# A change to a kernel

A Trainium2 kernel in raw Bass. Each change is traced through the code before it is run; then its result is given, and at the end why.

## The inputs

From the reference program:

~~~python
kernel_name = 'mk_xattn_ffn_d2_seqx_r4_b40b0f'
~~~

The reference program's inputs, by name, type and shape:

~~~text
x: float32 [2, 1024, 256]
ctx_1024: float32 [2, 77, 256]
mask_BxS2_bf1: bool [2, 77]
L0_xattn_Wq: float32 [256, 256]
L0_xattn_bq: float32 [256]
L0_xattn_Wk: float32 [256, 256]
L0_xattn_bk: float32 [256]
L0_xattn_Wv: float32 [256, 256]
L0_xattn_bv: float32 [256]
L0_xattn_Wo: float32 [256, 256]
L0_xattn_bo: float32 [256]
L0_xattn_rk_table: float32 [257, 16]
L0_xattn_rv_table: float32 [257, 16]
L0_ffn_router_weight: float32 [8, 256]
L0_ffn_router_bias: float32 [8]
L0_ffn_gate_up_proj: float32 [8, 256, 1024]
L0_ffn_gate_up_bias: float32 [8, 1024]
L0_ffn_down_proj: float32 [8, 512, 256]
L0_ffn_down_bias: float32 [8, 256]
L1_xattn_ln_x_g: float32 [256]
L1_xattn_ln_x_b: float32 [256]
L1_xattn_ln_l_g: float32 [256]
L1_xattn_ln_l_b: float32 [256]
L1_xattn_qn_g: float32 [64]
L1_xattn_kn_g: float32 [64]
L1_xattn_Wq: float32 [256, 1024]
L1_xattn_Wkv: float32 [256, 2048]
L1_xattn_Wout: float32 [1024, 256]
L1_xattn_bout: float32 [256]
L1_ffn_Wg: float32 [256, 8]
L1_ffn_W1: float32 [8, 256, 1024]
L1_ffn_b1: float32 [8, 1024]
L1_ffn_W2: float32 [8, 1024, 256]
L1_ffn_b2: float32 [8, 256]
~~~

## The kernel

This version passes the check below. Parts that the changes do not touch are left out, as marked.

~~~python
from contextlib import ExitStack, contextmanager
import concourse.bass as bass
from concourse import mybir
import numpy as np
F32 = mybir.dt.float32
F32R = mybir.dt.float32r
BF16 = mybir.dt.bfloat16
I32 = mybir.dt.int32
U32 = mybir.dt.uint32
U8 = mybir.dt.uint8
ALU = mybir.AluOpType
ACT = mybir.ActivationFunctionType
AX = mybir.AxisListType
P = 128
BATCH, SEQ, E = 2, 1024, 256
CTX = 77
# ... lines 17 to 41 left out
KT_TILES = SEQ // P + 1
# ... lines 43 to 136 left out
def layer0_attention(nc, I, xres, ident):
    with phase(nc) as ctx:
# ... lines 139 to 154 left out
        with ExitStack() as c2:
            sb2 = lambda n, s, d=F32: c2.enter_context(nc.sbuf_tensor(f"a0p_{n}", s, d))
# ... lines 157 to 188 left out
            step, bias_ready, tails = sem2("step"), sem2("bias_ready"), sem2("tails")
# ... lines 190 to 274 left out
        for n, t in enumerate(near_tiles):
# ... lines 276 to 292 left out
        py = ctx.enter_context(nc.psum_tensor("a0_py", [P, BANK], F32))
# ... lines 294 to 300 left out
        step = sem("step")
        DHEADS = 2
        DGROUPS = H0 // DHEADS
        def rounds(t):
# ... lines 305 to 309 left out
            return [r for i, k in enumerate(keys) for r in (k, band[2 * i], band[2 * i + 1])]
        ROUNDS = [(i, r, blocks) for i, t in enumerate(value_order) for r, blocks in enumerate(rounds(t))]
        until = [min(TILES, soft_order.index(t) + 2) if t in far_tiles else TILES for t in value_order[1:]] + [TILES]
        ahead = [list(range(until[i - 1] if i else 1, until[i])) for i in range(TILES)]
        assert max(map(len, ahead)) == 2
        prob_slot = {t: i % 3 for i, t in enumerate(far_tiles)}
        round_ends = {value_order[i]: n + 1 for n, (i, r, _) in enumerate(ROUNDS)}
# ... lines 317 to 330 left out
        def _(sp):
# ... lines 332 to 338 left out
            for n, t in enumerate(near_tiles):
                sp.wait_ge(p_done, soft_order.index(t) + 1)
                sheared = bass.AP(prob_d, n * P * BAND * H0 + (P - 1) * H0, [[(BAND - 1) * H0, P], [1, CTX * H0]])
                sp.dma_start(sheared, near_prob[:, n].rearrange("p j h -> p (j h)")).then_inc(p_stored, 16)
            for n, t in enumerate(near_tiles):
# ... lines 344 to 355 left out
        def _(pe):
            for n, t in enumerate(near_tiles):
# ... lines 358 to 376 left out
            def turn(n):
                i, r, blocks = ROUNDS[n]
                t = value_order[i]
                if r == 0:
                    pe.wait_ge(p_done, soft_order.index(t) + 1)
                if n >= 2:
                    pe.wait_ge(t_out, n - 1)
                if is_band(blocks) and not is_band(ROUNDS[n - 1][2]):
                    pe.wait_ge(p_back[near_tiles.index(t)], 16)
                for j, block_ in enumerate(blocks):
# ... lines 387 to 390 left out
                    if c is None:
                        ins = nc.tensor.transpose(pt[n % 2][0:CTX, j, :], near_prob[:, near_tiles.index(t), :, h], ident[:, :])
                    else:
                        rows = slice(c * (BAND // 2), (c + 1) * (BAND // 2))
                        ins = nc.tensor.transpose(pt[n % 2][0:BAND // 2, j, :],
                                                  band_prob[:, near_tiles.index(t) % 2, rows, h], ident[:, :])
                ins.then_inc(t_done, 1)
            def weigh(n):
                i, r, blocks = ROUNDS[n]
                t = value_order[i]
                b = t // (SEQ // P)
                pe.wait_ge(t_out, n + 1)
                if r == 0 and i:
                    pe.wait_ge(o_out, i)
                for j, block_ in enumerate(blocks):
                    if t not in near_tiles:
                        h, heads = first_head[block_], heads_in[block_]
                        ins = nc.tensor.matmul(po[:, h:h + heads, :], probT[:, n % 2, j, :], vpacked[:, block_, b, 0:heads, :],
                                               start=r == 0 and j == 0, stop=True, skip_group_check=True)
                        continue
                    h, c = block_
                    if c is None:
                        rows, rhs, dst = CTX, vones[:, 0, b, h, :], po[:, h, :]
                    else:
                        g, m = divmod(h, GROUP)
                        rows, dst = BAND // 2, po[:, g * GROUP:(g + 1) * GROUP, :]
                        rhs = rv[:, near_tiles.index(t) % NEAR, c, GROUP - 1 - m:2 * GROUP - 1 - m, :]
                    ins = nc.tensor.matmul(dst, probT[0:rows, n % 2, j, :], rhs,
                                           start=r == 0 and j == 0, stop=True, skip_group_check=True)
                ins.then_inc(pt_used, 1)
# ... lines 421 to 438 left out
            for n, (i, r, blocks) in enumerate(ROUNDS):
                if n + 1 < len(ROUNDS):
                    turn(n + 1)
                weigh(n)
# ... lines 443 to 453 left out
        def _(act):
# ... lines 455 to 463 left out
            def soft(i):
                t = soft_order[i]
                act.wait_ge(s_shift, i + 1)
                if t not in near_tiles and far_tiles.index(t) >= 3:
                    act.wait_ge(t_done, round_ends[far_tiles[far_tiles.index(t) - 3]])
                dst = (near_prob[:, near_tiles.index(t)].rearrange("p k h -> p h k") if t in near_tiles else
# ... lines 470 to 472 left out
            for n, (i, r, blocks) in enumerate(ROUNDS):
# ... lines 474 to 492 left out
        def _(dve):
            s = Steps(dve, step)
            nc.vector.memset(prob[:, :, H0 * CTX:], 0.0).then_inc(padded, 1)
            def shift(i):
# ... lines 497 to 499 left out
                if t in near_tiles:
                    dve.wait_ge(d_back[near_tiles.index(t)], 16)
                    for j in range(SB):
                        ins = nc.vector.tensor_tensor(
                            biased[:, j * GB:(j + 1) * GB, :], src[:, j],
                            near_scores[:, near_tiles.index(t), :, j * GB:(j + 1) * GB].rearrange("p k h -> p h k"), ALU.add)
# ... lines 506 to 541 left out
        Wr, br, iota, lane, before = constants
# ... lines 543 to 578 left out
        step, shifted, exps = sem("step"), sem("shifted"), sem("exps")
# ... lines 580 to 722 left out
        py = ps("py", [P, BANK])
# ... lines 724 to 727 left out
        step, gate_ready, sig_ready = sem("step"), sem("gate_ready"), sem("sig_ready")
# ... lines 729 to 884 left out
def mixture(nc, I, xres, ident, layer, out=None):
# ... lines 886 to 905 left out
            sb3 = lambda n, s, d=F32: c3.enter_context(nc.sbuf_tensor(f"{name}_{n}", s, d))
            Wr, br = sb3("Wr", [P, EC, NE]), sb3("br", [P, NE])
            iota = sb3("iota", [P, P])
            lane = sb3("lane", [P, 2])
            before = sb3("before", [P, P])
            lent = TILES // FC
            xn = down[:, NE - lent:, :, :].rearrange("p e f n -> p (e f) n")
            xnT = down[:, NE - 2 * lent:NE - lent, :, :].rearrange("p e f n -> p (e f n)").rearrange("p (c t) -> p c t", c=EC)
            lists["row1h"] = bdown[:, :, :].rearrange("p e n -> p (e n)").bitcast(BF16).rearrange("p (s r) -> p s r", r=P)
            def load_down(sp, experts_):
                for e in experts_:
                    sp.dma_start(down[:, e], I[wdown][e].rearrange("(c p) n -> p c n", p=P)).then_inc(weights_loaded, 16)
            def refill(sp, logits_done, inverse_done):
                sp.wait_ge(rows_stored, 16 * TILES)
                load_down(sp, range(NE - lent, NE))
                sp.wait_ge(logits_done, 1)
                load_down(sp, range(NE - 2 * lent, NE - lent))
                sp.wait_ge(inverse_done, 1)
                sp.dma_start(bdown[:, :, :].rearrange("p e n -> p (e n)"),
                             I[wbdown].to_broadcast([P, NE * E])).then_inc(weights_loaded, 16)
            constants = [(Wr[:, :, :], I[f"L{layer}_router"].rearrange("(c p) n -> p c n", p=P)),
                         (iota[:, :], I["iota"].to_broadcast([P, P])), (lane[:, :], I["lane"]), (before[:, :], I["before"])]
            if layer == 0:
                constants.append((br[:, :], I["L0_ffn_router_bias"].to_broadcast([P, NE])))
            with nc.Block() as block:
                @block.sync
                def _(sp):
                    for dst, src in constants:
                        sp.dma_start(dst, src).then_inc(constants_loaded, 16)
                    for e in range(NE):
                        sp.dma_start(up[:, e], I[wup][e].rearrange("(c p) n -> p c n", p=P)).then_inc(weights_loaded, 16)
                    sp.dma_start(bup[:, :, :].rearrange("p e n -> p (e n)"),
                                 I[wbup].to_broadcast([P, NE * E * 4])).then_inc(weights_loaded, 16)
                    load_down(sp, range(NE - 2 * lent))
            layer_norm(nc, f"{name}ln", xres, xn, ident, xnT, store=(xn_rows, rows_stored))
            route(nc, f"{name}r", layer, xnT, lists, (Wr, br, iota, lane, before), (constants_loaded, 16 * len(constants)), refill)
            c3.close()
            experts(nc, f"{name}e", layer, ident, lists, xn_rows, y_rows, up, down, bup, bdown,
                    (weights_loaded, 16 * (2 * NE + 2)), ff)
        combine(nc, f"{name}c", gates, y_rows, xres, out)
class Pair:
    def __init__(self, g, b, hp, parity):
        self.g, self.b, self.hp, self.parity = g, b, hp, parity
    def previous(self):
        if isinstance(self.g, int):
            return Pair(self.g - 1, *divmod(self.g - 1, PAIRS), 1 - self.parity) if self.g else None
        return Pair(self.g - 1, self.b, self.hp - 1, 1 - self.parity)
    def next(self):
        if isinstance(self.g, int):
            return Pair(self.g + 1, *divmod(self.g + 1, PAIRS), 1 - self.parity) if self.g + 1 < BATCH * PAIRS else None
        return Pair(self.g + 1, self.b, self.hp + 1, 1 - self.parity)
UNITS = 2 * (SEQ // P)
# ... lines 958 to 969 stand in the diff
    return (pair, u + by) if u + by < UNITS else (pair.next(), u + by - UNITS)
def group_before(pair, u, by):
    gi = u // 4 - by
    return (pair, gi) if gi >= 0 else (pair.previous(), gi + GROUPS)
def all_pairs(engine, body):
    for b in range(BATCH):
        first, last = b * PAIRS, (b + 1) * PAIRS - 1
        body(Pair(first, b, 0, 0))
        with engine.Fori(0, PAIRS // 2 - 1) as i:
            for r in (1, 2):
                body(Pair(i * 2 + (first + r), b, i * 2 + r, r % 2))
        body(Pair(last, b, PAIRS - 1, (PAIRS - 1) % 2))
def layer1_attention(nc, I, xres, ident):
    with phase(nc) as outer:
        OC = H1 * D1 // P
        Wout, bout = (outer.enter_context(nc.sbuf_tensor(f"a1o_{n}", s, F32)) for n, s in (("Wout", [P, OC, E]), ("bout", [P, E])))
        w_out_loaded = nc.alloc_semaphore("a1o_w_out_loaded")
        attn = outer.enter_context(ExitStack())
        sb = lambda n, s, d=F32: attn.enter_context(nc.sbuf_tensor(f"a1_{n}", s, d))
        sem = lambda n: nc.alloc_semaphore(f"a1_{n}")
        latT = sb("latT", [P, EC, TOKENS])
        ctxT = sb("ctxT", [P, EC, BATCH * CTX])
        valid = sb("valid", [CTX, BATCH])
        gamma = sb("gamma", [P, 1])
        maskf = sb("maskf", [P, BATCH, CTX])
        with ExitStack() as c2:
            sb2 = lambda n, s, d=F32: c2.enter_context(nc.sbuf_tensor(f"a1n_{n}", s, d))
            sem2 = lambda n: nc.alloc_semaphore(f"a1n_{n}")
            lat = sb2("lat", [P, TILES, E])
            lat2 = sb2("lat2", [P, TILES, E])
            lng, lnb = sb2("lng", [P, EC]), sb2("lnb", [P, EC])
            cng, cnb = sb2("cng", [P, EC]), sb2("cnb", [P, EC])
            qg, kg = sb2("qg", [P, 1]), sb2("kg", [P, 1])
            mask = sb2("mask", [P, BATCH, CTX], U8)
            maskT = sb2("maskT", [CTX, BATCH], U8)
            maskn = sb2("maskn", [P, BATCH, CTX])
            stand_in = sb2("stand_in", [P, EC, BATCH * CTX])
            c = sb2("c", [CTX, BATCH, E])
            stats, moments = sb2("stats", [CTX, BATCH, 6]), sb2("moments", [CTX, BATCH, 2])
            var, expo, rstd = sb2("var", [CTX, BATCH]), sb2("expo", [CTX, BATCH]), sb2("rstd", [CTX, BATCH])
            cn = sb2("cn", [CTX, BATCH, E])
            pc = c2.enter_context(nc.psum_tensor("a1_pc", [P, EC, BATCH, 128], F32))
            loaded, step, expo_set, var_done, rstd_done = (sem2(n) for n in ("loaded", "step", "expo_set", "var_done", "rstd_done"))
            cn_done, pc_done, ctxT_done, gamma_done = (sem2(n) for n in ("cn_done", "pc_done", "ctxT_done", "gamma_done"))
            with nc.Block() as block:
                @block.sync
                def _(sp):
                    for dst, src in ((lng, "ln_l_g"), (lnb, "ln_l_b"), (cng, "ln_x_g"), (cnb, "ln_x_b")):
                        sp.dma_start(dst[:, :], I[f"L1_xattn_{src}"]).then_inc(loaded, 16)
                    sp.dma_start(qg[:, :], I["L1_xattn_qn_g"]).then_inc(loaded, 16)
                    sp.dma_start(kg[:, :], I["L1_xattn_kn_g"]).then_inc(loaded, 16)
                    sp.dma_start(mask[:, :, :].rearrange("p b k -> p (b k)"),
# ... lines 1022 to 1028 left out
                def _(pool):
# ... lines 1030 to 1032 left out
                    nc.gpsimd.tensor_tensor(rstd[:, :], var[:, :], expo[:, :], ALU.pow).then_inc(rstd_done, 1)
                @block.vector
                def _(dve):
# ... lines 1036 to 1046 left out
                    v.tensor_scalar(var[:, :], moments[:, :, 1], LN_EPS, None, ALU.add).then_inc(var_done, 1)
# ... lines 1048 to 1081 left out
        S = SEQ // P
# ... lines 1083 to 1086 left out
        knat, qnat = sb("knat", [P, KT_TILES, P]), sb("qnat", [P, S, P])
        square = sb("square", [P, KT_TILES, P])
        kvar, qvar = sb("kvar", [P, KT_TILES * 2]), sb("qvar", [P, S * 2])
        kinv, qinv = sb("kinv", [P, KT_TILES * 2]), sb("qinv", [P, S * 2])
# ... lines 1091 to 1107 left out
        po = attn.enter_context(nc.psum_tensor("a1_po", [P, BANK], F32))
        po_t = po[:, 0:2 * P]
        sums, py = slot[0][:, SEQ + P:SEQ + 3 * P], slot[1][:, SEQ + P:SEQ + P + E]
        filled, act_freed, dve_freed = sem("filled"), sem("act_freed"), sem("dve_freed")
        set_up, padded, squared, bounded, powered, scaled, summed = (
            sem(n) for n in ("set_up", "padded", "squared", "bounded", "powered", "scaled", "summed"))
        high, qhigh, qlow, bank_filled, part_peaked, peaked = (
            sem(n) for n in ("high", "qhigh", "qlow", "bank_filled", "part_peaked", "peaked"))
        exped, turned, probT_act, probT_dve, row_summed, inverted, widened, r_turned, r_out = (
            sem(n) for n in ("exped", "turned", "probT_act", "probT_dve", "row_summed", "inverted", "widened", "r_turned", "r_out"))
        weighed, normalised, y_done, added, based = (sem(n) for n in ("weighed", "normalised", "y_done", "added", "based"))
        k_spread, q_spread = sem("k_spread"), [sem(f"q_spread{k}") for k in range(2)]
        w_loaded = [sem(f"w_loaded{i}") for i in range(2)]
        NSET = 3
        FOLDS = D1.bit_length() - 1
        HALF = S // 2
        block = attn.enter_context(nc.Block())
        @block.sync
        def _(sp):
            def load_weights(hp, parity):
                sp.dma_start(W[:, parity].rearrange("p i c n -> p (i c n)"),
                             I["L1_xattn_Wpair"][bass.ds(hp, 1)].rearrange("a p i c n -> p (a i c n)")
                             ).then_inc(w_loaded[parity], 16)
            for i in range(2):
                load_weights(i, i)
            def spread_keys(pair):
                sp.wait_ge(dve_freed, count(pair, "Ktc", SPLIT))
                for h in range(2):
                    for half in range(2):
                        sp.dma_start(KHL[half * D1:(half + 1) * D1, pair.parity, h, :, 0:KEYS].bitcast(F32),
                                     KT[h * D1:(h + 1) * D1, :, :].bitcast(F32)).then_inc(k_spread, 16)
            def spread_queries(pair, k):
                sp.wait_ge(qlow, pair.g * 2 + (k + 1))
                for h in range(2):
                    for part in range(2):
                        sp.dma_start(QHL[part * D1:(part + 1) * D1, pair.parity, h, k * BANK:(k + 1) * BANK].bitcast(F32),
                                     QT[h * D1:(h + 1) * D1, part, k * BANK:(k + 1) * BANK].bitcast(F32)).then_inc(q_spread[k], 16)
            def body(pair):
                if not isinstance(pair.g, int) or pair.g + 2 < BATCH * PAIRS:
                    sp.wait_ge(filled, count(pair, "Vb", PIECES))
                    load_weights((pair.hp + 2) % PAIRS if isinstance(pair.g, int) else pair.hp + 2, pair.parity)
                spread_keys(pair)
                for k in range(2):
                    spread_queries(pair, k)
            all_pairs(sp, body)
            sp.wait_ge(w_loaded[0], 16 * (BATCH * PAIRS // 2 + 1))
            sp.wait_ge(w_loaded[1], 16 * (BATCH * PAIRS // 2))
        @block.gpsimd
        def _(pool):
            g_ = nc.gpsimd
            g_.memset(expo[:, :], -0.5).then_inc(set_up, 1)
            g_.memset(one[:, :], 1.0).then_inc(set_up, 1)
            g_.memset(knat[:, KT_TILES - 1, :], 0.0).then_inc(set_up, 1)
# ... lines 1161 to 1167 stand in the diff
                    g_.tensor_tensor(sq, nat[:, :, :], nat[:, :, :], ALU.mult).then_inc(squared, 1)
                    pool.wait_ge(squared, n * 2 + (j + 1))
                    half, folds = sq.rearrange("p t (h d) -> p (t h) d", h=2), FOLDS
                    for k in range(folds):
                        w = D1 >> (k + 1)
                        g_.tensor_tensor(half[:, :, 0:w], half[:, :, 0:w], half[:, :, w:2 * w], ALU.add).then_inc(summed, 1)
                        if k + 1 < folds:
                            pool.wait_ge(summed, (n * 2 + j) * folds + (k + 1))
                    pool.wait_ge(bounded, n * 2 + (j + 1))
                    g_.tensor_tensor(inv[:, :], var[:, :], expo[:, 0:2 * tiles], ALU.pow).then_inc(powered, 1)
                    pool.wait_ge(powered, n * 2 + (j + 1))
                    x = nat[:, :, :].rearrange("p t (h d) -> p (t h) d", h=2)
                    g_.tensor_tensor(x, x, inv[:, :].unsqueeze(2).to_broadcast([P, 2 * tiles, D1]), ALU.mult).then_inc(scaled, 1)
                for k, step in enumerate(QUERY_TURNS):
                    cols = slice(k * BANK, (k + 1) * BANK)
                    if not first:
                        pool.wait_ge(q_spread[k], n * 64)
                    pool.wait_ge(act_freed, count(pair, step, COPIED))
                    g_.tensor_tensor(QT[:, 0, cols], qgam[:, k, :], one[:, :].to_broadcast([P, BANK]), ALU.mult).then_inc(qhigh, 1)
                    pool.wait_ge(qhigh, n * 2 + (k + 1))
                    g_.tensor_tensor(QT[:, 1, cols], qgam[:, k, :], QT[:, 0, cols], ALU.subtract).then_inc(qlow, 1)
            body(Pair(0, 0, 0, 0), True)
            pool.wait_ge(w_out_loaded, 32)
            g_.tensor_tensor(xres[:, :, :], xres[:, :, :], bout[:, :].unsqueeze(1).to_broadcast([P, TILES, E]),
                             ALU.add).then_inc(based, 1)
            body(Pair(1, 0, 0, 1), False)
            with pool.Fori(1, BATCH * PAIRS // 2) as i:
                for r in range(2):
                    body(Pair(i * 2 + r, 0, 0, r), False)
        @block.tensor
        def _(pe):
            t_ = nc.tensor
            def project(out, x, i, parity):
                for c in range(EC):
                    ins = t_.matmul(out, x[:, c, :], W[:, parity, i, c, :], start=c == 0, stop=c == EC - 1)
                return ins
            def piece(pair, step):
                k = PIECES.index(step)
                if k or not (isinstance(pair.g, int) and pair.g == 0):
                    before = PIECES[k - 1]
                    owner = pair if k else Pair(pair.g - 1, 0, 0, 0)
                    if before in COPIED:
                        pe.wait_ge(act_freed, count(owner, before, COPIED))
                    else:
                        pe.wait_ge(dve_freed, count(owner, before, SPLIT))
                if k == 0:
                    pe.wait_ge(w_loaded[pair.parity], (pair.g - pair.parity) * 8 + 16)
                b, par = pair.b, pair.parity
                ctx = ctxT[:, :, b * CTX:(b + 1) * CTX]
                lo = HALF if step.endswith("b") else 0
                if step == "c":
                    project(side[0:CTX, 0:P], ctx, 1, par)
                    ins = project(side[0:CTX, P:2 * P], ctx, 2, par)
                elif len(step) == 2:
                    for j in range(HALF):
                        t = b * S + lo + j
                        ins = project(side[:, j * P:(j + 1) * P], latT[:, :, t * P:(t + 1) * P], "QKV".index(step[0]), par)
                else:
                    pe.wait_ge(scaled, pair.g * 2 + (1 if step[0] == "K" else 2))
                    nat = knat if step[0] == "K" else qnat
                    if step == "Ktc":
                        ins = t_.transpose(side[:, 0:CTX], nat[0:CTX, S, :], ident[0:CTX, 0:CTX])
                    else:
                        for j in range(HALF):
                            ins = t_.transpose(side[:, j * P:(j + 1) * P], nat[:, lo + j, :], ident[:, :])
                ins.then_inc(filled, 1)
            def score(pair, u):
                out = slot[u % 2]
                t, h = tile_head(u)
                if u == 0:
                    pe.wait_ge(k_spread, (pair.g + 1) * 64)
                if u % (UNITS // 2) == 0:
                    pe.wait_ge(q_spread[u // (UNITS // 2)], (pair.g + 1) * 64)
                q = QHL[:, pair.parity, h, t * P:(t + 1) * P]
                for lo, hi in ((0, BANK), (BANK, SEQ), (SEQ, W2)):
                    for part in range(2):
                        ins = t_.matmul(out[:, lo:hi], q, KHL[:, pair.parity, h, part, lo:hi],
                                        start=part == 0, stop=part == 1)
                    ins.then_inc(bank_filled, 1)
            def turn(pair, u):
                out = slot[u % 2]
                t_.transpose(out[0:CTX, SEQ:SEQ + P], prob[:, u % 2, SEQ:KEYS], ident[:, :]).then_inc(turned, 1)
                for j in range(S):
                    ins = t_.transpose(out[:, j * P:(j + 1) * P], prob[:, u % 2, j * P:(j + 1) * P], ident[:, :])
                    if j % HALF == HALF - 1:
                        ins.then_inc(turned, 1)
            def weigh(pair, gi, part):
                if part == 0:
                    pe.wait_ge(probT_act, pair.g * UNITS + (gi + 1) * 4)
                    pe.wait_ge(probT_dve, pair.g * UNITS + (gi + 1) * 4)
                    if gi or not (isinstance(pair.g, int) and pair.g == 0):
                        pe.wait_ge(normalised, pair.g * GROUPS + gi)
                    if gi == 0:
                        pe.wait_ge(act_freed, count(pair, "Vb", COPIED))
                for j in PARTS[part]:
                    rows = P if j < S else CTX
                    for h in range(2):
                        ins = t_.matmul(po_t[h * D1:(h + 1) * D1, :], V[0:rows, pair.parity, j, h, :], probT[0:rows, gi % 2, j, h, :],
                                        start=j == PARTS[0][0], stop=j == PARTS[-1][-1])
                if part == len(PARTS) - 1:
                    ins.then_inc(weighed, 1)
            def turn_sums(pair, gi):
                pe.wait_ge(widened, pair.g * GROUPS + (gi + 1))
                for t in range(2):
                    ins = t_.transpose(sums[:, t * P:(t + 1) * P],
                                       rwide[:, t, :, :].rearrange("p h d -> p (h d)"), ident[:, :])
                ins.then_inc(r_turned, 1)
            def project_outputs(pair, gi, t):
                if t == 0:
                    pe.wait_ge(normalised, pair.g * GROUPS + (gi + 1))
                t_.matmul(py, OT[:, t * P:(t + 1) * P], Wout[:, bass.ds(pair.hp, 1), :].rearrange("p a n -> p (a n)"),
                          start=True, stop=True).then_inc(y_done, 1)
            start = Pair(0, 0, 0, 0)
            for step in PIECES:
                piece(start, step)
            pe.wait_ge(padded, 10)
            score(start, 0)
            score(start, 1)
            pe.wait_ge(w_out_loaded, 32)
            def body(pair):
# ... lines 1288 to 1294 stand in the diff
                        project_outputs(*two_before, u // 2 % 2)
# ... lines 1296 to 1303 stand in the diff
                        pe.wait_ge(probT_dve, pair.g * UNITS + (u + 1))
                        score(*nxt)
            all_pairs(pe, body)
            last = Pair(BATCH * PAIRS - 1, BATCH - 1, PAIRS - 1, (PAIRS - 1) % 2)
            pe.wait_ge(probT_act, BATCH * PAIRS * UNITS)
            turn_sums(last, GROUPS - 1)
            project_outputs(last, GROUPS - 2, 0)
            for part in range(len(PARTS)):
                weigh(last, GROUPS - 1, part)
            for gi, t in ((GROUPS - 2, 1), (GROUPS - 1, 0), (GROUPS - 1, 1)):
                pe.wait_ge(added, BATCH * PAIRS * GROUPS * 2 - (GROUPS - gi) * 2 + t)
                project_outputs(last, gi, t)
        @block.scalar
        def _(act):
            a_ = nc.scalar
            def piece(pair, step):
                act.wait_ge(filled, count(pair, step, PIECES))
                first = isinstance(pair.g, int) and pair.g == 0
                lo = HALF if step.endswith("b") else 0
                half = side[:, :].rearrange("p (t h d) -> p t h d", h=2, d=D1)
                Vp = V[:, pair.parity]
                K = knat[:, :, :].rearrange("p t (h d) -> p t h d", h=2)
                Q = qnat[:, :, :].rearrange("p t (h d) -> p t h d", h=2)
                if step == "Ka" and first:
                    act.wait_ge(set_up, NSET)
                if step in QUERY_TURNS:
                    k = QUERY_TURNS.index(step)
                    if not first:
                        act.wait_ge(qlow, pair.g * 2 - (1 - k))
                    a_.activation(qgam[:, k, :], side[:, :], ACT.Copy, scale=gamma[:, 0:1]).then_inc(act_freed, 1)
                elif step in ("Ka", "Kb", "Qa", "Qb"):
                    a_.activation((K if step[0] == "K" else Q)[:, lo:lo + HALF], half, ACT.Copy).then_inc(act_freed, 1)
                elif step == "c":
                    a_.activation(K[0:CTX, S], half[0:CTX, 0], ACT.Copy)
                    a_.activation(Vp[0:CTX, S], half[0:CTX, 1], ACT.Identity,
                                  scale=valid[:, pair.b:pair.b + 1]).then_inc(act_freed, 1)
                elif step[0] == "V":
                    a_.activation(Vp[:, lo:lo + HALF], half, ACT.Copy).then_inc(act_freed, 1)
                else:
                    if step == "Kta" and not first:
                        act.wait_ge(k_spread, pair.g * 64)
                    lo = {"Kta": 0, "Ktb": BANK, "Ktc": SEQ}[step]
                    hi = min(lo + BANK, KEYS)
                    a_.activation(KT[:, 0, lo:hi], side[:, 0:hi - lo], ACT.Copy).then_inc(high, 1)
            def exponentials(pair, u):
                act.wait_ge(peaked, pair.g * UNITS + (u + 1))
                bias = npeak[:, u % 2:u % 2 + 1]
                a_.activation(prob[:, u % 2, 0:SEQ], slot[u % 2][:, 0:SEQ], ACT.Exp, bias=bias, accum_out=latent_sum[:, u % 2:u % 2 + 1])
                a_.activation(prob[:, u % 2, SEQ:KEYS], slot[u % 2][:, SEQ:KEYS], ACT.Exp, bias=bias).then_inc(exped, 1)
            def copy_rest(pair, u):
                one_before, two_before = group_before(pair, u, 1), group_before(pair, u, 2)
                if u % 2 == 1 and two_before[0]:
                    act.wait_ge(added, (two_before[0].g * GROUPS + two_before[1]) * 2 + (u // 2 % 2 + 1))
                if u % 4 == 2 and one_before[0]:
                    act.wait_ge(r_out, one_before[0].g * GROUPS + (one_before[1] + 1))
                act.wait_ge(turned, (pair.g * UNITS + u) * 3 + 3)
                t, h = tile_head(u)
                a_.activation(probT[:, u // 4 % 2, HALF:KT_TILES, h, u % 2 * P:(u % 2 + 1) * P],
                              slot[u % 2][:, HALF * P:KT_TILES * P].rearrange("p (t q) -> p t q", q=P), ACT.Copy).then_inc(probT_act, 1)
            start = Pair(0, 0, 0, 0)
            for step in PIECES:
                piece(start, step)
            exponentials(start, 0)
# ... lines 1367 to 1378 stand in the diff
            v = nc.vector
            for p in range(2):
                for h in range(2):
                    for part in range(2):
                        v.memset(KHL[:, p, h, part, KEYS:W2].bitcast(F32), 0.0).then_inc(padded, 1)
            for i in range(2):
                v.memset(slot[i][:, 2 * BANK:], 0.0).then_inc(padded, 1)
            def peak(pair, u):
                n = (pair.g * UNITS + u) * 3
                part = part_peak[:, u % 2, :]
                for i, (lo, hi, banks) in enumerate(((0, BANK, 1), (BANK, KEYS, 3))):
                    dve.wait_ge(bank_filled, n + banks)
                    v.tensor_reduce(part[:, i:i + 1], slot[u % 2][:, lo:hi], AX.X, ALU.max).then_inc(part_peaked, 1)
                dve.wait_ge(part_peaked, (pair.g * UNITS + u) * 2 + 2)
                v.tensor_reduce(npeak[:, u % 2:u % 2 + 1], part, AX.X, ALU.max, negate=True).then_inc(peaked, 1)
            def piece(pair, step):
                if step in SPLIT:
                    dve.wait_ge(high, count(pair, step, SPLIT))
                    lo = {"Kta": 0, "Ktb": BANK, "Ktc": SEQ}[step]
# ... lines 1398 to 1405 stand in the diff
                    v.tensor_scalar(var[:, :], sums[:, :, 0], D1 * 1e-16, None, ALU.max).then_inc(bounded, 1)
            def copy_first(pair, u):
                dve.wait_ge(turned, (pair.g * UNITS + u) * 3 + 2)
                t, h = tile_head(u)
                v.tensor_copy(probT[:, u // 4 % 2, 0:HALF, h, u % 2 * P:(u % 2 + 1) * P],
                              slot[u % 2][:, 0:HALF * P].rearrange("p (t q) -> p t q", q=P)).then_inc(probT_dve, 1)
            def row_sum(pair, u):
                dve.wait_ge(exped, pair.g * UNITS + (u + 1))
                if u or not (isinstance(pair.g, int) and pair.g == 0):
                    dve.wait_ge(row_summed, pair.g * UNITS + u)
                t, h = tile_head(u)
                v.tensor_tensor_reduce(masked[:, :], prob[:, u % 2, SEQ:KEYS], maskf[:, pair.b, :], 1.0,
                                       latent_sum[:, u % 2:u % 2 + 1], ALU.mult, ALU.add,
                                       accum_out=rsum[:, u // 4 % 2, u % 2, h:h + 1]).then_inc(row_summed, 1)
            def invert(pair, gi):
                r = rsum[:, gi % 2, :, :]
                dve.wait_ge(row_summed, (pair.g * GROUPS + (gi + 1)) * 4)
                v.reciprocal(r, r).then_inc(inverted, 1)
                dve.wait_ge(inverted, pair.g * GROUPS + (gi + 1))
                v.tensor_copy(rwide[:, :, :, :], r.unsqueeze(3).to_broadcast([P, 2, 2, D1])).then_inc(widened, 1)
            def copy_sums(pair, gi):
                dve.wait_ge(r_turned, pair.g * GROUPS + (gi + 1))
                v.tensor_copy(rT[:, :], sums).then_inc(r_out, 1)
            def normalise(pair, gi):
                dve.wait_ge(r_out, pair.g * GROUPS + (gi + 1))
                dve.wait_ge(weighed, pair.g * GROUPS + (gi + 1))
                v.tensor_tensor(OT[:, :], po_t, rT[:, :], ALU.mult).then_inc(normalised, 1)
            def add_outputs(pair, gi, t):
                dve.wait_ge(y_done, (pair.g * GROUPS + gi) * 2 + (t + 1))
                x = xres[:, pair.b * S + 2 * gi + t, :]
                v.tensor_tensor(x, x, py, ALU.add).then_inc(added, 1)
            start = Pair(0, 0, 0, 0)
            for step in PIECES:
                piece(start, step)
                bound(start, step)
            peak(start, 0)
            peak(start, 1)
            dve.wait_ge(based, 1)
            def body(pair):
                after = pair.next()
                for u in range(UNITS):
# ... lines 1447 to 1453 stand in the diff
                        add_outputs(*two_before, u // 2 % 2)
                    if u % 4 == 2 and one_before[0]:
                        dve.wait_ge(turned, (pair.g * UNITS + u) * 3 + 1)
                        copy_sums(*one_before)
                    copy_first(pair, u)
                    row_sum(pair, u)
                    if u % 4 == 3:
                        invert(pair, u // 4)
# ... lines 1462 to 1467 stand in the diff
            last = Pair(BATCH * PAIRS - 1, BATCH - 1, PAIRS - 1, (PAIRS - 1) % 2)
            normalise(last, GROUPS - 2)
            dve.wait_ge(normalised, BATCH * PAIRS * GROUPS - 1)
            copy_sums(last, GROUPS - 1)
            for t in range(2):
                add_outputs(last, GROUPS - 2, t)
            normalise(last, GROUPS - 1)
            for t in range(2):
                add_outputs(last, GROUPS - 1, t)
            dve.wait_ge(added, BATCH * PAIRS * GROUPS * 2)
        attn.close()
def layer0_mixture(nc, I, xres, ident):
    mixture(nc, I, xres, ident, 0)
def layer1_mixture(nc, I, xres, ident, out=None):
    mixture(nc, I, xres, ident, 1, out)
PHASES = [layer0_attention, layer0_mixture, layer1_attention, layer1_mixture]
def lay_out(inputs):
    a = {n: np.asarray(v) for n, v in inputs.items()}
    out = {"x": a["x"], "ident": np.eye(P, dtype=np.float32)}
    for n in ("Wq", "Wk", "Wv", "Wo"):
        out[f"L0_xattn_{n}T"] = a[f"L0_xattn_{n}"].T
    out["ctxT"] = a["ctx_1024"].reshape(BATCH * CTX, E).T
    for n in ("bq", "bk"):
        out[f"L0_xattn_{n}"] = a[f"L0_xattn_{n}"].reshape(EC, P).T
    for n in ("bv", "bo"):
        out[f"L0_xattn_{n}"] = a[f"L0_xattn_{n}"].reshape(1, E)
    out["head_mask"] = (np.arange(P)[:, None] // D0 == np.arange(GROUP)).astype(np.float32)
    rows = np.clip(np.arange(BAND)[None, :] - (P - 1) - P * np.arange(NEAR)[:, None], -REACH, REACH) + REACH
    out["rel_k"] = np.tile(np.moveaxis(a["L0_xattn_rk_table"][rows], 2, 0), (GROUP, 1, 1))
    out["rel_v"] = a["L0_xattn_rv_table"][rows].reshape(NEAR, 2, BAND // 2, D0).transpose(2, 0, 1, 3)
    out["rv_far"] = np.tile(a["L0_xattn_rv_table"][0], H0)[None, :]
    out["iota"] = np.arange(P, dtype=np.float32)[None, :]
    out["lane"] = np.stack([np.arange(P), DUMP + np.arange(P)], 1).astype(np.float32)
    out["before"] = np.triu(np.ones((P, P), np.float32), 1)
    out["L0_router"] = a["L0_ffn_router_weight"].T
    out["L0_ffn_router_bias"] = a["L0_ffn_router_bias"][None, :]
    out["L1_router"] = a["L1_ffn_Wg"]
    for n in ("L0_ffn_gate_up_proj", "L0_ffn_down_proj", "L1_ffn_W1", "L1_ffn_W2"):
        out[n] = a[n]
    for n in ("L0_ffn_gate_up_bias", "L0_ffn_down_bias", "L1_ffn_b1", "L1_ffn_b2"):
        out[n] = a[n].reshape(1, -1)
    for n in ("ln_x_g", "ln_x_b", "ln_l_g", "ln_l_b"):
        out[f"L1_xattn_{n}"] = a[f"L1_xattn_{n}"].reshape(EC, P).T
    for n in ("qn_g", "kn_g"):
        out[f"L1_xattn_{n}"] = np.tile(a[f"L1_xattn_{n}"], 2)[:, None]
    out["mask"] = a["mask_BxS2_bf1"].reshape(1, -1).view(np.uint8)
    out["maskT"] = a["mask_BxS2_bf1"].T.view(np.uint8)
    out["ctx"] = a["ctx_1024"]
    wq, wkv = (a[f"L1_xattn_{n}"].reshape(EC, P, -1, P) for n in ("Wq", "Wkv"))
    by_pair = np.stack([wq, wkv[:, :, :PAIRS], wkv[:, :, PAIRS:]]).transpose(3, 2, 0, 1, 4)
    out["L1_xattn_Wpair"] = by_pair[[p % PAIRS for p in range(PAIRS + 1)]]
    out["L1_xattn_Wout"] = a["L1_xattn_Wout"]
    out["L1_xattn_bout"] = a["L1_xattn_bout"][None, :]
    return {n: np.ascontiguousarray(v) for n, v in out.items()}
# ... lines 1522 to 1541 left out
~~~

## The check

Each version is built for the chip and then run in the instruction-level simulator with its race detector on. The run must end, and the outputs must be finite and agree with the reference within bounds. A version can fail by a data race, a semaphore race, a deadlock, NaN or inf, wrong values, a read of memory that it has not written, or a refusal by the build. The simulator fills memory that was never written with NaN and refuses most reads of bytes that still belong to an earlier tile.

## Change 1, to the kernel above

~~~diff
--- before.py
+++ after.py
@@ -958,12 +958,13 @@
 GROUPS = UNITS // 4
 def tile_head(u):
     return u // 4 * 2 + u % 2, u // 2 % 2
-PARTS = [[8, 0], [1, 2], [3, 4], [5, 6, 7]]
-PIECES = ["Ka", "Kb", "c", "Qa", "Qb", "Va", "Vb", "Kta", "Ktb", "Ktc", "Qta", "Qtb"]
+PARTS = [[8, 0, 1, 2], [3, 4, 5, 6, 7]]
+PIECES = ["Ka", "c", "Kb", "Qa", "Qb", "Kta", "Va", "Ktb", "Ktc", "Qta", "Vb", "Qtb"]
 QUERY_TURNS = ["Qta", "Qtb"]
 SPLIT = ["Kta", "Ktb", "Ktc"]
+TURNED = SPLIT + QUERY_TURNS
 COPIED = [p for p in PIECES if p not in SPLIT]
-PIECE_OF = dict(enumerate(PIECES[:10] + [None] + QUERY_TURNS))
+PIECE_OF = dict(zip([0, 1, 2, 4, 6, 7, 8, 9, 10, 11, 12, 13], PIECES))
 def count(pair, step, steps):
     return pair.g * len(steps) + (steps.index(step) + 1)
 def ahead(pair, u, by):
@@ -1161,7 +1162,7 @@
             pool.wait_ge(set_up, NSET)
             def body(pair, first):
                 n = pair.g
-                for j, (nat, var, inv, step) in enumerate(((knat, kvar, kinv, "c"), (qnat, qvar, qinv, "Qb"))):
+                for j, (nat, var, inv, step) in enumerate(((knat, kvar, kinv, "Kb"), (qnat, qvar, qinv, "Qb"))):
                     tiles = nat.shape[1]
                     pool.wait_ge(act_freed, count(pair, step, COPIED))
                     sq = square[:, 0:tiles, :]
@@ -1288,7 +1289,7 @@
                 after = pair.next()
                 for u in range(UNITS):
                     one_before, two_before = group_before(pair, u, 1), group_before(pair, u, 2)
-                    if after and PIECE_OF.get(u):
+                    if after and u % 2 == 1 and PIECE_OF.get(u):
                         piece(after, PIECE_OF[u])
                     pe.wait_ge(exped, pair.g * UNITS + (u + 1))
                     if u % 2 == 1 and two_before[0]:
@@ -1296,8 +1297,10 @@
                     if u % 4 == 2 and one_before[0]:
                         turn_sums(*one_before)
                     turn(pair, u)
-                    if one_before[0]:
-                        weigh(*one_before, u % 4)
+                    if after and u % 2 == 0 and PIECE_OF.get(u):
+                        piece(after, PIECE_OF[u])
+                    if one_before[0] and u % 2 == 1:
+                        weigh(*one_before, u // 2 % 2)
                     nxt = ahead(pair, u, 2)
                     if nxt[0]:
                         pe.wait_ge(probT_act, pair.g * UNITS + (u + 1))
@@ -1367,12 +1370,14 @@
             def body(pair):
                 after = pair.next()
                 for u in range(UNITS):
-                    if after and PIECE_OF.get(u):
+                    if after and u % 2 == 1 and PIECE_OF.get(u):
                         piece(after, PIECE_OF[u])
                     copy_rest(pair, u)
                     nxt = ahead(pair, u, 1)
                     if nxt[0]:
                         exponentials(*nxt)
+                    if after and u % 2 == 0 and PIECE_OF.get(u):
+                        piece(after, PIECE_OF[u])
             all_pairs(act, body)
         @block.vector
         def _(dve):
@@ -1398,8 +1403,8 @@
                     hi = min(lo + BANK, KEYS)
                     v.tensor_tensor(KT[:, 1, lo:hi], side[:, 0:hi - lo], KT[:, 0, lo:hi], ALU.subtract).then_inc(dve_freed, 1)
             def bound(pair, step):
-                if step in ("Qb", "Ktb"):
-                    j = int(step == "Ktb")
+                if step in ("Qa", "Va"):
+                    j = int(step == "Va")
                     var = (kvar, qvar)[j]
                     dve.wait_ge(summed, pair.g * (2 * FOLDS) + (j + 1) * FOLDS)
                     sums = square[:, 0:(KT_TILES, S)[j], :].rearrange("p t (h d) -> p (t h) d", h=2)
@@ -1447,7 +1452,7 @@
                     one_before, two_before = group_before(pair, u, 1), group_before(pair, u, 2)
                     if u % 4 == 0 and two_before[0]:
                         normalise(*two_before)
-                    if after and PIECE_OF.get(u):
+                    if after and u % 2 == 1 and PIECE_OF.get(u):
                         piece(after, PIECE_OF[u])
                     if u % 2 == 1 and two_before[0]:
                         dve.wait_ge(turned, (pair.g * UNITS + u) * 3 + 1)
@@ -1462,6 +1467,8 @@
                     nxt = ahead(pair, u, 2)
                     if nxt[0]:
                         peak(*nxt)
+                    if after and u % 2 == 0 and PIECE_OF.get(u):
+                        piece(after, PIECE_OF[u])
                     if after and PIECE_OF.get(u):
                         bound(after, PIECE_OF[u])
             all_pairs(dve, body)
~~~

### Trace

1. The diff, in order.
 - `PARTS` goes from four parts to two. `PIECES` becomes Ka, c, Kb, Qa, Qb, Kta, Va, Ktb, Ktc, Qta, Vb, Qtb. `TURNED` is added. `COPIED` follows as Ka, c, Kb, Qa, Qb, Va, Qta, Vb, Qtb (9). `PIECE_OF` maps u=0,1,2,4,6,7,8,9,10,11,12,13 to the pieces.
 - Pool: the K square waits on "Kb" instead of "c".
 - PE body: odd-u pieces stay before the turn, even-u pieces follow it; `weigh` runs at odd u only, part `u // 2 % 2`.
 - Act body: even-u pieces follow `exponentials`.
 - DVE: `bound` triggers on "Qa" and "Va"; even-u pieces follow `peak`.

2. Counts. All engines use `count` over the same lists. `filled` is incremented in PE order, `act_freed` in ACT order, `dve_freed` over SPLIT = Kta, Ktb, Ktc in DVE order. Even/odd placement still keeps increasing u on each engine, so the k-th increment is the k-th listed. `TURNED` has no printed use.

3. `side` hand-over. PE `piece` waits for the previous piece: before "Va" comes Kta, in SPLIT, so `dve_freed`; before "Ktb" comes Va, so `act_freed`. For Kta, ACT writes KT[:,0] and increments `high`; DVE waits `high`, reads `side`, then frees it, so ACT's reading also ended. For k=0 the previous is Qtb of the prior pair, in COPIED. This closes.

4. Pool and knat. Is knat whole before the square? ACT order is Ka, c, Kb; Kb is third in COPIED, and the ACT queue is in order with its increments at completion. The c piece writes rows 0:CTX of tile S before its `act_freed`. Waiting for Kb covers all three. Qb is fifth, covering qnat.

5. Is knat free when the next pair's Ka is written? ACT writes Ka of g+1 after `filled` for Ka, which PE gave after Qtb of g was freed, after Ktc had read knat. PE waits `scaled` for Kt pieces, so Pool had finished too. V: Va of g+1 writes parity 1-p, last read by `weigh` of g-1. At g's body, `weigh(one_before)` at u=1,3 handles (g-1, last group). Va is at u=8, well after; does anything tie ACT to those weighs? ACT's Va waits `filled` for Va, issued on PE after the u=3 `weigh`, and matmuls complete in order. Closed.

6. `weigh` reads of V at gi=0: `pe.wait_ge(act_freed, count(pair, "Vb", COPIED))`, with Vb now eighth of nine; c and Va precede it. Vb sits at u=12 of the previous body, before weigh (g,0) at u=5 of g. The weights: SP reloads W[parity] after `filled` of "Vb". Vb is now eleventh; only Qtb follows, which uses no W. Q and K projections all precede it. PE waits `w_loaded` at k=0 with (g-parity)*8+16: two loads per... unchanged.

7. Pool's `bound` handshake and DVE order. Pool for j=0: square after Kb, folds, then waits `bounded` ≥ 2n+1. DVE `bound` fires with "Qa" (u=4) for j=0, "Va" (u=8) for j=1. PE Kta at u=7 waits `scaled` ≥ 2g+1: needs bounded 1, given by DVE at the end of u=4. DVE's `summed` wait there needs ACT Kb, at the end of ACT u=2. No cycle. For Q: j=1 needs ACT Qb at u=6, DVE `bound` at the end of u=8, after DVE's `piece(Va)`, which is nothing for a non-SPLIT step. PE next needs scaled 2g+2 at Qta, u=11. At DVE u=8, `bound` follows `peak` (unit 10), which waits on PE `score` of unit 10 at PE u=8, after PE piece Va at u=8. Va waits `dve_freed` Kta, done by DVE at u=7 start. Closed.

8. Square buffer reuse: Pool's j=1 square overwrites `square` after `bounded`/`scaled` of j=0 in Pool's stream. The DVE read of `sums` for K ends at `bounded`, on which Pool waits. Next pair's j=0 follows Pool's wait for bounded 2n+2. In the prologue, DVE runs bound at "Qa" (j=0), then piece Kta waits `high`, then bound at "Va" j=1. PE Kta needs scaled 1 only; Pool's j=1 needs Qb from ACT, ahead of Kta. Fine. Does Pool reach the queries? They wait `act_freed` for Qta.

9. Deadlock test for odd pieces, which run before the turn. PE u=7 Kta waits `act_freed` Qb, which ACT does at the end of its u=6, after exponentials(7). exponentials(7) needs peak(7), which DVE does at the end of its u=5. PE score(7) was at u=5. ACT Qb needs `filled` Qb, from PE u=6 after the turn. Closed. PE u=9 Ktb waits ACT Va at end of u=8: after exponentials(9), peak(9) at DVE u=7. Closed. PE u=10 Ktc, after turn(10), waits `dve_freed` Ktb: DVE u=9 start, waits `high`, ACT u=9 start. Closed. PE u=11 Qta waits `dve_freed` Ktc, which DVE does at the end of u=10 after peak(12); peak(12) needs score(12) at PE u=10, which needs `probT_act` 11 and `probT_dve` 11 from copies at u=10. ACT Ktc at end of u=10 follows exponentials(11): peak(11), DVE u=9. Closed. It also waits scaled 2g+2, after DVE's u=8 bound. u=12 Vb waits Qta (ACT u=11 start); ACT Qta needs qlow g*2-1, old. u=13 Qtb waits Vb at ACT end of u=12, after exponentials(13), peak(13) at DVE u=11. Closed.

10. u=0 and u=1: PE Ka after turn(0) waits Qtb of g (ACT u=13 of the previous body). PE u=1 "c" waits ACT Ka at end of u=0; u=2 Kb waits c at ACT u=1. Closed.

11. PE u=1: is `weigh` part 0, `weighed` at u=3, consistent with `normalise` at u%4==0 on two_before? At u=4, `group_before` by 2 is the group weighed at u=1 and 3. Part 0 waits `normalised` g*GROUPS+gi, the earlier group, normalised at DVE u=0. Previously this came at u=0 of the group; now later. In part 0 the `probT` waits for the whole former group hold. `probT` buffer reuse: copies at group gi+2 (u=4 on) write parity gi%2. Formerly weigh part 3 at u%4==3; still at 3, and DVE u=4 `normalise` waits `weighed` before `copy_first`. ACT's copy at u=4: `turned` for unit 4 comes from PE after the u=3 weigh, in matmul completion order. Closed.

12. PSUM. `po_t` is a bank apart; its start flag is j==PARTS[0][0]=8 and stop 7, as before, each h its own partition halves. `sums` lies in slot[0] bank SEQ+P, and `py` in slot[1]'s third bank. At odd u, PE `project_outputs` precedes the turn, and DVE add waits turned part 1; those lines are unchanged. `weigh` at odd u now follows turn with only po. `side` is outside the slots by the printed names; its allocation is left out.

13. turn_sums at u%4==2 waits `widened`; DVE `normalise` uses rT from `copy_sums` at u=2 of the group, then at u=0 of the next. Final tail: `weigh(last, GROUPS-1, part)` loops over len(PARTS), with part 0 waiting `normalised` for GROUPS-2, and DVE's tail does normalise(last, GROUPS-2) first. DVE needs `weighed` of GROUPS-2, made at the body's u=13 and 15. Closed.

14. KT and spreads. ACT Kta at u=7 waits k_spread g*64, SP's spread of the earlier pair. SP's body now waits `filled` Vb before `spread_keys`, and PE's `score(pair, 0)` at u=14 of the prior body waits k_spread. Is there a cycle? SP's load wait for Vb (u=12) precedes spread_keys of the same pair; PE reaches Vb without needing that spread: Qta (u=11) needs `dve_freed` Ktc and Pool's `scaled`, and Pool's Q gains wait for the previous q_spread. ACT's Vb and Qtb need none. Score(after, 0) at u=14 follows. In the prologue, score follows all pieces. KHL of parity is read by pair g-2's scores, long complete: SP waits on `dve_freed` Ktc, downstream of later PE work. Closed.

15. Semaphore crossing: `act_freed` gains no second incrementer. `high`'s other incrementer does not exist in print. DVE KT[:,1] Ktc write and ACT's next KT write are ordered by k_spread as before.

16. Race on `qgam`: ACT Qta waits qlow g*2-1, i.e. the earlier pair's first half. Same. `square` DVE `var` write against Pool's pow read of the old kvar: Pool's powered precedes its next squares, hence `summed`. Closed.

17. Weighing: no unordered access or cycle was found. The riskiest new access is `weigh` of c/Va/Vb under the reordered list, held by the `act_freed` wait on "Vb"; next is Pool's K square, held by the wait on "Kb". The forecast is a pass, with residual risk in the left-out declarations.

Verdict before the run: it passes the check (chance of passing: 82 in 100).

### Result

The version failed with a data race.

~~~text
RaceCondition: Single-core race (core 0)
WRITE(a1_V) without proper synchronization with prior op READ(a1_V) which is PE instruction #2012, but this WRITE is only synchronized with PE instructions through #2001.
Prior Instruction I-6630 :  PE Matmult wait:S[a1_normalised]>=R[PE_tmp_6604] out=[dt.float32@a1_po_set:[[512, 64], [1, 256]]] in=[dt.float32@a1_probT_set+8704:[[9216, 77], [1, 256]], dt.float32@a1_V_set+1024:[[2304, 77], [1, 64]]] start_tensor_calc=True stop_tensor_calc=False tile_size=(128, 64) tile_position=(0, 0) 
Current Instruction I-10489 : ACT Activation out=[dt.float32@a1_V_set+1024:[[2304, 77], [1, 128]]] in=[dt.float32@a1_side_set+128:[[512, 77], [1, 128]], 0, dt.float32@a1_valid_set:[[2, 77], [1, 1]], 0] func=ActivationFunctionType.Identity  update:S[a1_act_freed]++1
~~~

## Trying a fix

The message sets ACT's masked V copy of piece "c" (V offset 1024, parity 0, tile 8) against a matmul of `weigh` on that tile. `PIECE_OF` puts "c" at u=1, where PE runs `piece` before `turn` and `weigh`. From #2001, the last projection of "c", come one `project_outputs` matmul (#2002) and nine transposes (#2003 to #2011); #2012 is the first matmul of `weigh` part 0, for the last group of the pair before, which shares its parity with `after`. `filled` for "c" therefore covers no such read. Before the change that part ran at u=0 and "c" came at u=2. Step 5 of the trace tested Va and left out tile 8. "c" must be projected after the u=1 `weigh`. Mapping "c" to u=2 and Kb to u=3 gives that on all engines without a new wait. Va and Vb follow the u=3 `weigh` already.

~~~diff
--- before.py
+++ after.py
@@ -965,5 +965,5 @@
 TURNED = SPLIT + QUERY_TURNS
 COPIED = [p for p in PIECES if p not in SPLIT]
-PIECE_OF = dict(zip([0, 1, 2, 4, 6, 7, 8, 9, 10, 11, 12, 13], PIECES))
+PIECE_OF = dict(zip([0, 2, 3, 4, 6, 7, 8, 9, 10, 11, 12, 13], PIECES))
 def count(pair, step, steps):
     return pair.g * len(steps) + (steps.index(step) + 1)
~~~

PE issues "c" after the u=1 `weigh`, so its `filled` orders ACT's write behind both reads of tile 8. List order and counts stay. Kb at u=3 waits for ACT's "c" at the end of u=2, which needs only `exponentials` of unit 3 and the peak from DVE u=1. Pool's K square still precedes the `bound` at u=4. No new cycle appears; the residual risk is another race that this one hid. Chance of passing: 88 in 100.

The patched version passed the check.

The pass confirms that moving "c" behind the `u=1` `weigh` removes the race; the patched version was not run on a chip. The patch cures the fault without a new wait. It gives up the "c" slot at `u=1`, and Kb now stands before `turn` at `u=3`. The forecast's "needs only" is false: ACT's "c" also follows `copy_rest` at `u=2`, with its waits on `turned` and `r_out`. Issuing "c" on PE at `u=1` between `weigh` and the wait before `score` would order it too (not run).

## Why change 1 failed

An increment on a PE matmul covers the matmuls issued up to it and none issued later; the Trainium skill says that matmuls complete in program order. Before the change part 0, `[8, 0]`, ran at `u=0` and "c" at `u=2`, so `filled` came after the read.

A chip could be harmed too: the skill calls unsynchronised access between engines a real hazard, and ACT may overwrite the context values before they are weighed (not run).

The trace in hindsight. Step 5 went wrong. It tested the reuse of `V` only through "Va": "Va is at u=8, well after". It let the Va rows stand for all of `V`, although step 4 had noted that "c" writes a tile S, and the "c" branch also writes `Vp[0:CTX, S]`. Step 6 asked only whether "c" came before pair g's own weighing, never whether it came after g-2's.

Step 10 passed through PE `u=1`, but for deadlock alone. Step 11 saw that part 0 now comes at `u=1` and followed only `weighed`, `normalised` and `probT`; step 12 added `po`, and neither looked at `V`.

Step 17 therefore wrongly says that no unordered access was found, and for `V` names only the `act_freed` wait on "Vb", which guards a read after a write and not this overwrite. The patched version changes only the `PIECE_OF` line, whose mapping step 1 had listed.

To carry over. When a change reorders pieces or regroups the parts of a weighing, check each piece that writes a double-buffered tile against the last read of that same tile two pairs earlier: something that the writer waits on must be ordered after that read. Here that is the `filled` increment, so it has to follow the read in the PE queue unless another wait orders the write.
